# A change to a kernel

A Trainium2 kernel in raw Bass. Each change is traced through the code before it is run; then its result is given, and at the end why.

## The inputs

From the reference program:

~~~python
kernel_name = 'mk_flamingo_gated_d1_seqx_r2_970b48'
~~~

The reference program's inputs, by name, type and shape:

~~~text
x: float32 [2, 2048, 512]
ctx_1024: float32 [2, 77, 512]
mask_BxSxS2_ik0: int32 [2, 2048, 77]
g_xattn: float32 [1]
g_ffn: float32 [1]
L0_xattn_Wq: float32 [512, 512]
L0_xattn_bq: float32 [512]
L0_xattn_Wk: float32 [512, 512]
L0_xattn_bk: float32 [512]
L0_xattn_Wv: float32 [512, 512]
L0_xattn_bv: float32 [512]
L0_xattn_Wo: float32 [512, 512]
L0_xattn_bo: float32 [512]
L0_ffn_gate_w: float32 [8, 512]
L0_ffn_w1: float32 [8, 512, 2048]
L0_ffn_w2: float32 [8, 2048, 512]
~~~

## The kernel

This version passes the check below. Parts that the changes do not touch are left out, as marked.

~~~python
from contextlib import ExitStack
import numpy as np
import concourse.bass as bass
from concourse import mybir
F32 = mybir.dt.float32
F32R = mybir.dt.float32r
BF16 = mybir.dt.bfloat16
I32 = mybir.dt.int32
U32 = mybir.dt.uint32
ALU = mybir.AluOpType
ACT = mybir.ActivationFunctionType
AX = mybir.AxisListType
P = 128
BANK = 512
EPS = 1e-5
MASKED = -1.0e30
BITS = 30
BITS_PER_STEP = 3
CANDS = 2 ** BITS_PER_STEP - 1
STEPS = BITS // BITS_PER_STEP
def wait(eng, sem, value):
    if not isinstance(value, int) or value > 0:
        eng.wait_ge(sem, value)
class Tally:
    def __init__(self, sem):
        self.sem, self.n = sem, 0
    def mark(self, ins):
        ins.then_inc(self.sem, 1)
        self.n += 1
        return self.n
def flamingo_layer(nc, x, ctx_in, mask, g_xattn, g_ffn, Wq, bq, Wk, bk, Wv, bv, Wo, bo, gate_w, w1, w2, out):
    B, S, D = x.shape
    J = ctx_in.shape[1]
    E, _, F = w1.shape
    CAP = 2 * S // E
    KD = D // P
    KF = F // P
    TB = S // P
    NT = B * TB
    Q = 4
    NQ = NT // Q
    QB = NQ // B
    NC = CAP // P
    G = B * E
    BJ = B * J
    JE = J + E
    NV = 5
    SCALE = float(D) ** -0.5
# ... lines 49 to 52 left out
    xn_rows = [nc.dram_tensor(f"xn_rows{b}", [S, D], F32, kind="Internal").ap() for b in range(B)]
# ... lines 54 to 58 left out
    with whole:
        def sem(name):
            return whole.enter_context(nc.semaphore(name))
        def keep(name, shape, dt):
            return whole.enter_context(nc.sbuf_tensor(name, shape, dt))
        bank = [whole.enter_context(nc.psum_tensor(f"bank{i}", [P, BANK], F32)) for i in range(8)]
# ... lines 65 to 73 left out
        def choice(name, dt, shape=(P, TB, E)):
            return chooser.enter_context(nc.sbuf_tensor(name, list(shape), dt))
# ... lines 76 to 106 left out
        def first(name, shape, dt, stack=early):
            return stack.enter_context(nc.sbuf_tensor(name, shape, dt))
# ... lines 109 to 181 left out
        dve_own = sem("dve_own")
# ... lines 183 to 193 left out
        routed = sem("routed")
        added = sem("added")
        logit_out = sem("logit_out")
        x1_out = [sem(f"x1_out{i}") for i in range(2)]
        xn_out = [sem(f"xn_out{i}") for i in range(2)]
# ... lines 199 to 244 left out
        BC = 3 * KD
        needs_in = {"cols": (0, 5 * 16), "ctx": (1, 16), "turn_k": (2, 16), "qk": (3, 16), "turn_v": (4, 16),
                    "turn_o": (5, 16)}
        def wait_evacuated(eng, n):
            eng.wait_ge(prep_act, n // 2 + 1)
            if n >= 1:
                eng.wait_ge(prep_dve, (n + 1) // 2)
        def prep_pe(pe):
            pe.wait_ge(consts, 1)
            for n, (name, i, after) in enumerate(steps):
                bk = bank[n % 2]
                if name in needs_in:
                    which, value = needs_in[name]
# ... lines 258 to 299 left out
                    for c in range(KD):
                        last = pe.matmul(bk[0:J, :], vT[:, c, i * J:(i + 1) * J], woT[:, c, :], start=(c == 0),
                                         stop=(c == KD - 1))
                elif name == "voT":
                    for k in range(KD):
                        last = pe.transpose(bk[:, k * J:(k + 1) * J], vo[0:J, i, k * P:(k + 1) * P],
                                            ident[0:J, 0:J])
                elif name == "vg":
                    for b in range(B):
                        for k in range(KD):
                            last = pe.matmul(bk[0:J, b * E:(b + 1) * E], voT[:, k, b, :], qkc[:, k, b, J:JE],
                                             start=(k == 0), stop=(k == KD - 1))
                last.then_inc(prep_full, 1)
        def prep_out(eng, mine, is_act):
            def copy(dst, src, scale=None, bias=None):
                if is_act:
                    if bias is not None:
                        return eng.activation(dst, src, ACT.Identity, bias=bias)
                    return eng.activation(dst, src, ACT.Copy, scale=1.0 if scale is None else scale)
                if bias is not None:
                    return eng.tensor_scalar(dst, src, bias, None, ALU.add)
                if scale is not None:
                    return eng.tensor_scalar(dst, src, scale, None, ALU.mult)
                return eng.tensor_copy(dst, src)
            for n, (name, i, _) in enumerate(steps):
                if (n % 2 == 0) != is_act:
                    continue
                bk = bank[n % 2]
                eng.wait_ge(prep_full, n + 1)
                if name == "cols":
                    last = copy(cols[:, :], bk[:, 0:BC + KD * E])
                elif name == "ctx":
                    last = copy(ctxT[:, :, i, :], bk[:, 0:KD * J].rearrange("p (k j) -> p k j", k=KD))
                elif name == "turn_k":
                    last = copy(wkT[:, i, :], bk[:, :])
                elif name == "turn_v":
                    last = copy(wvT[:, i, :], bk[:, :])
                elif name == "turn_o":
                    last = copy(woT[:, i, :], bk[:, :])
                elif name in ("kT", "vT"):
                    eng.wait_ge(prep_act, 1)
                    for h in range(2):
                        c = 2 * i + h
                        at = c + (0 if name == "kT" else KD)
                        last = copy((kT if name == "kT" else vT)[:, c, :], bk[:, h * BJ:(h + 1) * BJ],
                                    bias=cols[:, at:at + 1])
                elif name == "cb":
                    last = copy(cb[:, :, :].rearrange("p b j -> p (b j)"), bk[:, 0:BJ], scale=SCALE)
                elif name == "qk":
                    for h in range(2):
                        last = copy(qkg[:, 2 * i + h, :, 0:J],
                                    bk[:, h * BJ:(h + 1) * BJ].rearrange("p (b j) -> p b j", b=B), scale=SCALE)
                    if not is_act:
                        eng.wait_ge(prep_act, 1)
                        for b in range(B):
                            last = copy(qkg[:, :, b, J:JE], cols[:, BC:BC + KD * E].rearrange("p (k e) -> p k e", k=KD))
                elif name == "mean":
                    eng.wait_ge(prep_act, 6)
                    eng.wait_ge(prep_dve, 6)
                    last = eng.tensor_tensor(qkc[:, :, :, :].rearrange("p k b j -> p k (b j)"),
                                             qkg[:, :, :, :].rearrange("p k b j -> p k (b j)"),
                                             bk[:, 0:B * JE].unsqueeze(1).to_broadcast([P, KD, B * JE]), ALU.subtract)
                elif name == "vo":
                    eng.wait_ge(gates_done, 1)
                    eng.wait_ge(consts, 3)
                    eng.tensor_tensor(vo[0:J, i, :], bk[0:J, :], bo_all[:, :], ALU.add).then_inc(vo_sum, 1)
                    eng.wait_ge(vo_sum, i + 1)
                    last = eng.tensor_scalar(vo[0:J, i, :], vo[0:J, i, :], gates[0:J, 0:1], None, ALU.mult)
                elif name == "voT":
                    last = copy(voT[:, :, i, :], bk[:, 0:KD * J].rearrange("p (k j) -> p k j", k=KD))
                elif name == "vg":
                    last = copy(vg[0:J, :, :], bk[0:J, 0:B * E].rearrange("p (b e) -> p b e", b=B))
                last.then_inc(mine, 1)
        turns = []
        for it in range(NQ + 1):
            turns += [("x", it, i) for i in range(Q) if it < NQ]
            turns += [("e", it - 1, 0)] if it >= 1 else []
            turns += [("s", it, 0)] if it < NQ else []
        turn_at = {t: n for n, t in enumerate(turns)}
        T_BANKS = (2, 3, 4)
        O_BANKS = (bank[0], bank[1])
        SC_BANK, VG_BANK, CHOICE_BANK = bank[5], bank[6], bank[7]
        CHOOSE_FROM, PLACES = QB + 1, 4
        def turn_bank(turn):
            return bank[T_BANKS[turn_at[turn] % 3]]
        def pe_bank_free(pe, turn):
            wait(pe, turn_out, turn_at[turn] - 2)
        def attention_pe(pe, between):
            for it in range(NQ + 1):
                q = it
                if q < NQ:
                    pe.wait_ge(x_in[q % 3], 16 * (q // 3 + 1))
                    for i in range(Q):
                        pe_bank_free(pe, ("x", q, i))
                        for k in range(KD):
                            last = pe.transpose(turn_bank(("x", q, i))[:, k * P:(k + 1) * P],
                                                x_s[:, q % 3, i, k * P:(k + 1) * P], ident[:, :])
                        last.then_inc(turned, 1)
                        if i == 1:
                            between(it - 1, 2)
                else:
                    between(it - 1, 2)
                q = it - 1
                if q >= 0:
                    pe.wait_ge(exped, q + 1)
                    pe_bank_free(pe, ("e", q, 0))
                    for i in range(Q):
                        last = pe.transpose(turn_bank(("e", q, 0))[0:J, i * P:(i + 1) * P], ex[:, q % 2, i, :],
                                            ident[:, :])
                    last.then_inc(turned, 1)
                between(it - 1, 3)
                q = it
                if q < NQ:
                    b = q // QB
                    if q == 0:
                        wait_evacuated(pe, 13)
                    pe_bank_free(pe, ("s", q, 0))
                    pe.wait_ge(turn_out, turn_at["x", q, Q - 1] + 1)
                    for k in range(KD):
                        last = pe.matmul(turn_bank(("s", q, 0))[0:JE, :], qkc[:, k, b, :], xT[:, q % 2, k, :],
                                         start=(k == 0), stop=(k == KD - 1))
                        if k == 1:
                            between(it, 0)
                    last.then_inc(turned, 1)
                else:
                    between(it, 0)
                between(it, 1)
                for i in range(Q):
                    q = it - 1
                    if q >= 0:
                        b = q // QB
                        if i == 0:
                            if q == 0:
                                wait_evacuated(pe, len(steps) - 1)
                            pe.wait_ge(turn_out, turn_at["e", q, 0] + 1)
                            wait(pe, logit_out, q)
                        n = Q * q + i
                        wait(pe, added, n - 1)
                        pe.matmul(O_BANKS[n % 2][:, :], eT[:, q % 2, i * P:(i + 1) * P], vo[:, b, :],
                                  start=True, stop=True).then_inc(weighed, 1)
                        last = pe.matmul(VG_BANK[:, i * E:(i + 1) * E], eT[:, q % 2, i * P:(i + 1) * P], vg[:, b, :],
                                         start=True, stop=True)
                        if i == Q - 1:
                            last.then_inc(routed, 1)
                    q = it
                    if i == 0 and q < NQ:
                        pe.wait_ge(turn_out, turn_at["s", q, 0] + 1)
                        wait(pe, sc_ready, q)
                        for t in range(Q):
                            last = pe.transpose(SC_BANK[:, t * JE:(t + 1) * JE], sT[:, q % 2, t * P:(t + 1) * P],
                                                ident[0:JE, 0:JE])
                        last.then_inc(scored, 1)
            for it, place in ((NQ, 2), (NQ, 3), (NQ + 1, 0), (NQ + 1, 1), (NQ + 1, 2), (NQ + 1, 3)):
                between(it, place)
        def attention_act(act):
            def sums(q):
                act.wait_ge(x_in[q % 3], 16 * (q // 3 + 1))
                wait(act, stats1, q)
                for i in range(Q):
                    last = act.activation(spare[:, i, :], x_s[:, q % 3, i, :], ACT.Copy,
                                          accum_out=xsum[:, q % 2, i:i + 1])
                last.then_inc(x_summed, 1)
                act.wait_ge(x_summed, q + 1)
                act.activation(xmean[:, q % 2, :], xsum[:, q % 2, :], ACT.Copy, scale=-1.0 / D).then_inc(mean_ready, 1)
            def squares(q):
                act.wait_ge(mean_ready, q + 1)
                wait(act, normed1, q - 1)
                for i in range(Q):
                    last = act.activation(spare[:, i, :], x_s[:, q % 3, i, :], ACT.Square,
                                          bias=xmean[:, q % 2, i:i + 1], accum_out=xvar[:, q % 2, i:i + 1])
                last.then_inc(stats1, 1)
            sums(0)
            for it in range(NQ + 1):
                q = it
                if q < NQ:
                    for i in range(Q):
                        act.wait_ge(turned, turn_at["x", q, i] + 1)
                        if q >= 2:
                            act.wait_ge(turned, turn_at["s", q - 2, 0] + 1)
                        act.activation(xT[:, q % 2, :, i * P:(i + 1) * P],
                                       turn_bank(("x", q, i))[:, :].rearrange("p (k t) -> p k t", k=KD), ACT.Copy)\
                           .then_inc(turn_out, 1)
                q = it - 1
                if q >= 0:
                    act.wait_ge(turned, turn_at["e", q, 0] + 1)
                    wait(act, routed, q - 1)
                    act.wait_ge(consts, 3)
                    act.activation(eT[0:J, q % 2, :], turn_bank(("e", q, 0))[0:J, :], ACT.Copy).then_inc(turn_out, 1)
                if it == NQ:
                    for f in range(2):
                        weight_high_act(act, 0, f)
                q = it
                if q < NQ:
                    squares(q)
                    act.wait_ge(turned, turn_at["s", q, 0] + 1)
                    wait(act, scored, q - 1)
                    act.activation(sT[:, q % 2, :], turn_bank(("s", q, 0))[0:JE, :], ACT.Copy).then_inc(turn_out, 1)
                    if q + 1 < NQ:
                        sums(q + 1)
                    act.wait_ge(smax_ready, q + 1)
                    if q >= 2:
                        act.wait_ge(turned, turn_at["e", q - 2, 0] + 1)
                        act.wait_ge(added, Q * (q - 1))
                    for i in range(Q):
                        last = act.activation(ex[:, q % 2, i, :], sc[:, q % 2, i, :], ACT.Exp,
                                              bias=smaxn[:, q % 2, i:i + 1], accum_out=rsum[:, q % 2, i:i + 1])
                    last.then_inc(exped, 1)
                if it == CHOOSE_FROM:
                    choice_act(act, 0)
        def attention_pool(pool):
            own = Tally(pool_own)
            def first_deviations(q):
                s = q % 2
                pool.wait_ge(stats1, q + 1)
                own.mark(pool.tensor_scalar(norm1[:, s, 0, :], xvar[:, s, :], 1.0 / D, EPS, ALU.mult, ALU.add))
                pool.wait_ge(pool_own, own.n)
                pool.tensor_tensor(norm1[:, s, 1, :], norm1[:, s, 0, :], powers[:, :], ALU.pow).then_inc(normed1, 1)
            def second_deviations(q):
                mv, nm, s = mv2, norm2, q % 2
                own.mark(pool.tensor_scalar(nm[:, s, 0, :], mv[:, s, :, 1], EPS, None, ALU.add))
                own.mark(pool.tensor_scalar(nm[:, s, 1, :], mv[:, s, :, 0], -1.0, None, ALU.mult))
                pool.wait_ge(pool_own, own.n)
                pool.tensor_tensor(nm[:, s, 2, :], nm[:, s, 0, :], powers[:, :], ALU.pow).then_inc(deviated2, 1)
                pool.wait_ge(deviated2, q + 1)
                own.mark(pool.tensor_tensor(nm[:, s, 3, :], nm[:, s, 1, :], nm[:, s, 2, :], ALU.mult))
                pool.wait_ge(pool_own, own.n)
            def mask_biases(q):
                if q == 0:
                    pool.wait_ge(mask_in, 16)
                    pool.wait_ge(prep_dve, 5)
                wait(pool, sc_ready, q - 1)
                wait(pool, mask_ready, q)
                own.mark(pool.tensor_scalar(mflag[:, :, :], mask_i[:, Q * q:Q * q + Q, :], 0.0, MASKED,
                                            ALU.is_equal, ALU.mult))
                pool.wait_ge(pool_own, own.n)
                pool.tensor_tensor(mbias[:, q % 2, :, :], mflag[:, :, :],
                                   cb[:, q // QB, :].unsqueeze(1).to_broadcast([P, Q, J]), ALU.add)\
                    .then_inc(mask_ready, 1)
            mask_biases(0)
            first_deviations(0)
            for it in range(NQ + 1):
                if it + 1 < NQ:
                    mask_biases(it + 1)
                if it == NQ:
                    for f in range(2):
                        weight_low_pool(pool, 0, f)
                if it == 0:
                    first_deviations(1)
                q = it - 1
                if q >= 0:
                    pool.wait_ge(stats2, q + 1)
                    if q >= 2:
                        pool.wait_ge(logit_out, q - 1)
                        pool.wait_ge(xn_out[q % 2], 16 * (q // 2))
                    second_deviations(q)
                    for i in range(Q):
                        if i == Q // 2 and it + 1 < NQ:
                            first_deviations(it + 1)
                        pool.tensor_scalar(xn2[:, q % 2, i, :], x1[:, q % 2, i, :], norm2[:, q % 2, 2, i:i + 1],
                                           norm2[:, q % 2, 3, i:i + 1], ALU.mult, ALU.add).then_inc(normed2, 1)
        def attention_dve(dve, own, between):
            def step(ins):
                own.mark(ins)
                dve.wait_ge(dve_own, own.n)
            def logits_out(q):
                s = q % 2
                dve.wait_ge(routed, q + 1)
                step(dve.tensor_tensor(lg1[:, 0, :, :], VG_BANK[:, 0:Q * E].rearrange("p (i e) -> p i e", i=Q),
                                       rinv[:, s, :].unsqueeze(2).to_broadcast([P, Q, E]), ALU.mult))
                step(dve.tensor_tensor(lg1[:, 1, :, :], lg1[:, 0, :, :], xg1[:, s, :, :], ALU.add))
                dve.wait_ge(deviated2, q + 1)
                dve.tensor_tensor(logits[:, q // QB, (q % QB) * Q:(q % QB) * Q + Q, :], lg1[:, 1, :, :],
                                  norm2[:, s, 2, :].unsqueeze(2).to_broadcast([P, Q, E]), ALU.mult)\
                   .then_inc(logit_out, 1)
            def weigh(q, i):
                n = Q * q + i
                if i == 0:
                    dve.wait_ge(exped, q + 1)
                    step(dve.reciprocal(rinv[:, q % 2, :], rsum[:, q % 2, :]))
                    if q >= 2:
                        dve.wait_ge(x1_out[q % 2], 16 * (q // 2))
                        dve.wait_ge(normed2, Q * (q - 1))
                dve.wait_ge(weighed, n + 1)
                dve.scalar_tensor_tensor(out=x1[:, q % 2, i, :], in0=O_BANKS[n % 2][:, :],
                                         scalar=rinv[:, q % 2, i:i + 1], in1=x_s[:, q % 3, i, :],
                                         op0=ALU.mult, op1=ALU.add).then_inc(added, 1)
            for it in range(NQ + 2):
                for place in (0, 1):
                    between(it, place)
                if it >= 2:
                    logits_out(it - 2)
                if 0 <= it - 1 < NQ:
                    weigh(it - 1, 0)
                q = it
                if q < NQ:
                    bk = SC_BANK[:, 0:Q * JE].rearrange("p (i j) -> p i j", i=Q)
                    dve.wait_ge(scored, q + 1)
                    dve.wait_ge(normed1, q + 1)
                    dve.wait_ge(mask_ready, q + 1)
                    if q >= 1:
                        dve.wait_ge(exped, q)
                    own.mark(dve.tensor_copy(xg1[:, q % 2, :, :], bk[:, :, J:JE]))
                    for i in range(Q):
                        last = dve.scalar_tensor_tensor(out=sc[:, q % 2, i, :], in0=bk[:, i, 0:J],
                                                        scalar=norm1[:, q % 2, 1, i:i + 1],
                                                        in1=mbias[:, q % 2, i, :], op0=ALU.mult, op1=ALU.add)
                        own.mark(last) if i < Q - 1 else last.then_inc(sc_ready, 1)
                    dve.wait_ge(sc_ready, q + 1)
                    dve.wait_ge(dve_own, own.n)
                    step(dve.tensor_reduce(smax[:, q % 2, :], sc[:, q % 2, :, :], AX.X, ALU.max))
                    dve.tensor_scalar(smaxn[:, q % 2, :], smax[:, q % 2, :], -1.0, None, ALU.mult)\
                       .then_inc(smax_ready, 1)
                q = it - 1
                if 0 <= q < NQ:
                    for i in range(1, Q):
                        weigh(q, i)
                between(it, 2)
                if 0 <= q < NQ:
                    if q >= 1:
                        dve.wait_ge(stats2, q)
                    for i in range(Q):
                        dve.wait_ge(added, Q * q + i + 1)
                        own.mark(dve.bn_stats(st2[:, i, :], x1[:, q % 2, i, :]))
                    dve.wait_ge(dve_own, own.n)
                    for i in range(Q):
                        last = dve.bn_aggr(mv2[:, q % 2, i, :], st2[:, i, :])
                        own.mark(last) if i < Q - 1 else last.then_inc(stats2, 1)
                between(it, 3)
        def attention_over(eng):
            eng.wait_ge(logit_out, NQ)
            for i in range(2):
                eng.wait_ge(x1_out[i], 16 * (NQ // 2))
                eng.wait_ge(xn_out[i], 16 * (NQ // 2))
        NE = TB * E
        N_PIECES = STEPS + 3
        def flat(t):
            return t[:, :, :].rearrange("p t e -> p (t e)")
        def over_tiles(t):
            return t.unsqueeze(1).to_broadcast([P, TB, E])
        def tile_counts(dve, dst, flags):
            with nc.allow_low_precision(reason="counts up to 16"):
                return dve.tensor_reduce(dst, flags, AX.X, ALU.add)
        def choice_act(act, b):
            act.wait_ge(pdiff, b + 1)
            act.activation(flat(pexp), flat(prob), ACT.Exp).then_inc(pexped, 1)
        def choice_dve(dve, own, b, piece):
            def step(ins):
                own.mark(ins)
                dve.wait_ge(dve_own, own.n)
            over_e = [pstat[:, i, :].unsqueeze(2).to_broadcast([P, TB, E]) for i in range(3)]
            if piece == 0:
                dve.wait_ge(logit_out, QB * (b + 1))
                lg = logits[:, b, :, :]
                step(dve.tensor_reduce(pstat[:, 0, :], lg, AX.X, ALU.max))
                dve.tensor_tensor(prob[:, :, :], lg, over_e[0], ALU.subtract).then_inc(pdiff, 1)
                own.mark(dve.memset(found[:, 0, CANDS, :], 0.0))
                dve.wait_ge(pexped, b + 1)
                step(dve.tensor_reduce(pstat[:, 1, :], pexp[:, :, :], AX.X, ALU.add))
                step(dve.reciprocal(pstat[:, 2, :], pstat[:, 1, :]))
                step(dve.tensor_tensor(prob[:, :, :], pexp[:, :, :], over_e[2], ALU.mult))
            if 1 <= piece <= STEPS:
                s = piece - 1
                dve.wait_ge(bit_total, b * STEPS + s + 1)
                step(dve.scalar_tensor_tensor(out=found[:, s % 2, 0:CANDS, :],
                                              in0=CHOICE_BANK[:, 0:CANDS * E].rearrange("p (c e) -> p c e", c=CANDS),
                                              scalar=float(CAP), in1=cand[:, :, :].bitcast(F32),
                                              op0=ALU.is_ge, op1=ALU.mult))
                step(dve.tensor_reduce(found[:, 1 - s % 2, CANDS, :], found[:, s % 2, :, :].rearrange("p c e -> p e c"),
                                       AX.X, ALU.max))
            thr = found[:, STEPS % 2, CANDS, :]
            if piece < STEPS:
                s = piece
                step(dve.tensor_tensor(cand[:, :, :], bit_table[:, s, :, :].to_broadcast([P, CANDS, E]),
                                       found[:, s % 2, CANDS, :].bitcast(I32).unsqueeze(1).to_broadcast([P, CANDS, E]),
                                       ALU.bitwise_or))
                reach = dve.tensor_tensor(atleast[:, :, :, :],
                                          prob[:, :, :].unsqueeze(1).to_broadcast([P, CANDS, TB, E]),
                                          cand[:, :, :].bitcast(F32).unsqueeze(2).to_broadcast([P, CANDS, TB, E]),
                                          ALU.is_ge)
                if b == 0:
                    reach.then_inc(bit_count, 1)
                else:
                    step(reach)
                if b == 1:
                    tile_counts(dve, count[:, :, :], atleast[:, :, :, :].rearrange("p c t e -> p c e t"))\
                        .then_inc(bit_count, 1)
            elif piece == STEPS:
                step(dve.tensor_tensor(above[:, :, :], prob[:, :, :], over_tiles(thr), ALU.is_gt))
                step(dve.tensor_tensor(tied[:, :, :], prob[:, :, :], over_tiles(thr), ALU.is_equal))
                tile_counts(dve, count[:, 0, :], above[:, :, :].rearrange("p t e -> p e t")).then_inc(pick_in, 1)
                vals = values[:, b, :, :, :]
                step(dve.tensor_scalar(prob[:, :, :], prob[:, :, :], gates[:, 1:2], None, ALU.mult))
                step(dve.tensor_copy(vals[:, :, :, 2], prob[:, :, :]))
                step(dve.tensor_tensor(pexp[:, :, :], prob[:, :, :], vals[:, :, :, 2], ALU.subtract))
                step(dve.tensor_copy(vals[:, :, :, 3], pexp[:, :, :]))
            elif piece == STEPS + 1:
                dve.wait_ge(pick_sum, 2 * b + 1)
                step(dve.tensor_scalar(need[:, :], CHOICE_BANK[:, NE:NE + E], -1.0, float(CAP), ALU.mult, ALU.add))
                step(dve.tensor_tensor(fits[:, :, :], CHOICE_BANK[:, 0:NE].rearrange("p (t e) -> p t e", t=TB),
                                       over_tiles(need[:, :]), ALU.is_lt))
                step(dve.tensor_tensor(fits[:, :, :], fits[:, :, :], tied[:, :, :], ALU.mult))
# ... lines 701 to 704 left out
            elif piece == STEPS + 2:
                dve.wait_ge(pick_sum, 2 * b + 2)
                step(dve.tensor_copy(flat(place_i), CHOICE_BANK[:, 0:NE]))
                step(dve.tensor_scalar(flat(part_i), flat(place_i), P - 1, None, ALU.bitwise_and))
                step(dve.tensor_copy(slot_lo[:, b, :, :], part_i[:, :, :]))
# ... lines 710 to 713 left out
        def running_place(pe, flags):
            d, f = CHOICE_BANK[:, 0:NE], flat(flags)
            for s in range(1, TB):
                pe.matmul(d[:, s * E:], ones_m[:, :], f[:, 0:(TB - s) * E], start=(s == 1), stop=False,
                          skip_group_check=True)
            return pe.matmul(d, below_m[:, :], f, start=False, stop=True, skip_group_check=True)
        def choice_pe(pe, b, piece):
            if piece < STEPS:
                if b == 0 and piece == 0:
                    pe.wait_ge(consts, CONSTS)
                pe.wait_ge(bit_count, b * STEPS + piece + 1)
                total = CHOICE_BANK[:, 0:CANDS * E]
                if b == 0:
                    for t in range(TB):
# ... lines 728 to 733 left out
            elif piece == STEPS:
                pe.wait_ge(pick_in, 2 * b + 1)
                running_place(pe, tied)
                pe.matmul(CHOICE_BANK[:, NE:NE + E], ones_m[:, :], count[:, 0, :], start=True, stop=True)\
                  .then_inc(pick_sum, 1)
            elif piece == STEPS + 1:
                pe.wait_ge(pick_in, 2 * b + 2)
                running_place(pe, chosen).then_inc(pick_sum, 1)
        def beside_attention(do):
            def between(it, place):
                at = (it - CHOOSE_FROM) * PLACES + place - 2
                if 0 <= at < N_PIECES:
                    do(0, at)
            return between
        H_BANKS = (bank[4], bank[5])
        Y_BANKS = (bank[0], bank[1], bank[2], bank[3])
        X_BANKS, SLOT_BANK = (bank[6], bank[7]), bank[7]
        LAG = 2
        AHEAD = 3
        def hidden_pe(pe, e, b, f, inside=None):
            n = e * 2 * KF + b * KF + f
            if f == 0:
                pe.wait_ge(x_split, (e * 2 + b + 1) * NC)
            if b == 0:
                pe.wait_ge(w1_low, e * KF + f + 1)
            wait(pe, h_act, n - 1)
            for k in range(KD):
                for part, xpart in ((W1_HIGH, xTh), (W1_HIGH, xTl), (W1_LOW, xTh)):
                    last = pe.matmul(H_BANKS[f % 2][:, :], weights[:, f, part, k * P:(k + 1) * P],
                                     xpart[:, b, k, :],
                                     start=(k == 0 and part == W1_HIGH and xpart is xTh),
                                     stop=(k == KD - 1 and part == W1_LOW))
                if k == 1 and inside is not None:
                    choice_pe(pe, 1, inside)
            last.then_inc(h_sum, 1)
# ... lines 769 to 784 left out
        def slots_pe(pe, g):
            pe.wait_ge(hot, g + 1)
            for t in range(TB):
                last = pe.matmul(SLOT_BANK[:, 0:NC * NV], onehot[:, t, :],
                                 carried[:, t, :, :].rearrange("p c v -> p (c v)"),
                                 start=(t == 0), stop=(t == TB - 1))
            last.then_inc(slots_sum, 1)
        def tokens_pe(pe, g, c):
            pe.wait_ge(gathered[c], (g + 1) * 16)
            wait(pe, x_split, g * NC + c - 1)
            for k in range(KD):
                last = pe.transpose(X_BANKS[c % 2][:, k * P:(k + 1) * P], xg[:, c, k * P:(k + 1) * P], ident[:, :])
            last.then_inc(x_turned, 1)
        def hot_dve(dve, g, e, b):
            wait(dve, slots_sum, g)
            lo = slot_lo[:, b, :, bass.ds(e, 1)] if not isinstance(e, int) else slot_lo[:, b, :, e:e + 1]
            hi = slot_hi[:, b, :, bass.ds(e, 1)] if not isinstance(e, int) else slot_hi[:, b, :, e:e + 1]
            va = values[:, b, :, bass.ds(e, 1), :] if not isinstance(e, int) else values[:, b, :, e:e + 1, :]
            dve.tensor_tensor(onehot[:, :, :], iota_slot[:, :].unsqueeze(1).to_broadcast([P, TB, P]),
                              lo.to_broadcast([P, TB, P]), ALU.is_equal)
            dve.tensor_tensor(blockhot[:, :, :], iota_block[:, :].unsqueeze(1).to_broadcast([P, TB, NC]),
                              hi.to_broadcast([P, TB, NC]), ALU.is_equal).then_inc(slots_own, 1)
            dve.wait_ge(slots_own, g * 4 + 1)
            dve.tensor_tensor(carried[:, :, :, :], blockhot[:, :, :].unsqueeze(3).to_broadcast([P, TB, NC, NV]),
                              va.to_broadcast([P, TB, NC, NV]), ALU.mult).then_inc(hot, 1)
        def slots_dve(dve, g, e, b):
            dve.wait_ge(slots_sum, g + 1)
            dve.tensor_copy(got[:, :, :], SLOT_BANK[:, 0:NC * NV].rearrange("p (c v) -> p c v", c=NC))\
               .then_inc(slots_own, 1)
            dve.wait_ge(slots_own, g * 4 + 2)
            dve.tensor_tensor(slot_gate[:, b, 0, :], got[:, :, 3], got[:, :, 4], ALU.add).then_inc(slots_own, 1)
            dve.wait_ge(slots_own, g * 4 + 3)
            dve.tensor_tensor(slot_gate[:, b, 1, :], got[:, :, 2], slot_gate[:, b, 0, :], ALU.add)\
               .then_inc(slots_own, 1)
            for c in range(NC):
                wait(dve, scattered[c], (g - 1) * 16)
            row = dve.scalar_tensor_tensor(out=slot_row[:, b, :], in0=got[:, :, 0], scalar=float(P),
                                           in1=got[:, :, 1], op0=ALU.mult, op1=ALU.add)
            if b == 0:
                row.then_inc(slots_ready, 1)
            else:
                row.then_inc(row_ready, 1)
                dve.wait_ge(row_ready, e + 1)
                dve.tensor_scalar(slot_source[:, :], slot_row[:, b, :], float(-b * S), None, ALU.add)\
                   .then_inc(slots_ready, 1)
        def split_tokens_dve(dve, g, b, c):
            dve.wait_ge(x_turned, g * NC + c + 1)
            src = X_BANKS[c % 2][:, :].rearrange("p (k t) -> p k t", k=KD)
            high, low = xTh[:, b, :, c * P:(c + 1) * P], xTl[:, b, :, c * P:(c + 1) * P]
            dve.tensor_copy(high, src).then_inc(x_high, 1)
            dve.wait_ge(x_high, g * NC + c + 1)
            dve.tensor_tensor(low, src, high.bitcast(F32), ALU.subtract).then_inc(x_split, 1)
        def split_hidden_dve(dve, e, b, f):
            n = e * 2 * KF + b * KF + f
            dve.wait_ge(h_act, n + 1)
            wait(dve, y_sum, n - 1)
            dve.tensor_copy(hh[:, f % 2, :], hf[:, f % 2, :]).then_inc(h_high, 1)
            dve.wait_ge(h_high, n + 1)
            dve.tensor_tensor(hl[:, f % 2, :], hf[:, f % 2, :], hh[:, f % 2, :].bitcast(F32), ALU.subtract)\
               .then_inc(h_split, 1)
        def gelu_act(act, e, b, f):
            n = e * 2 * KF + b * KF + f
            act.wait_ge(h_sum, n + 1)
            wait(act, h_split, n - 1)
            act.activation(hf[:, f % 2, :], H_BANKS[f % 2][:, :], ACT.Gelu).then_inc(h_act, 1)
        def output_rows(eng, e, b, c, done):
            g = e * 2 + b
            eng.wait_ge(y_sum, e * 2 * KF + (b + 1) * KF)
            wait(eng, scattered[c], g * 16)
            gate = slot_gate[:, b, 1, c:c + 1]
            if eng is nc.scalar:
                ins = eng.activation(y[:, c, :], Y_BANKS[c][:, :], ACT.Copy, scale=gate)
            else:
                ins = eng.tensor_scalar(y[:, c, :], Y_BANKS[c][:, :], gate, None, ALU.mult)
            ins.then_inc(done, 1)
        def weight_high_act(act, e, f):
            n = e * KF + f
            used = (e - 1) * 2 * KF + KF + f + 1
            wait(act, h_sum, used)
            wait(act, y_sum, used)
            act.wait_ge(w1_in[f % 2], e * (KF // 2) * 16 + (f // 2 + 1) * 16)
            act.activation(weights[:, f, W1_HIGH, :], raw1[:, f % 2, :, :].rearrange("p k f -> p (k f)"), ACT.Copy).then_inc(w1_high, 1)
            act.wait_ge(w2_in[f % 2], e * (KF // 2) * 16 + (f // 2 + 1) * 16)
            act.activation(weights[:, f, W2_HIGH, :], raw2[:, f % 2, :], ACT.Copy).then_inc(w2_high, 1)
        def weight_low_pool(pool, e, f):
            n = e * KF + f
            pool.wait_ge(w1_high, n + 1)
            pool.tensor_tensor(weights[:, f, W1_LOW, :], raw1[:, f % 2, :, :].rearrange("p k f -> p (k f)"),
                               weights[:, f, W1_HIGH, :].bitcast(F32), ALU.subtract)\
                .then_inc(w1_low, 1)
            pool.wait_ge(w2_high, n + 1)
            pool.tensor_tensor(weights[:, f, W2_LOW, :], raw2[:, f % 2, :], weights[:, f, W2_HIGH, :].bitcast(F32),
                               ALU.subtract)\
                .then_inc(w2_low, 1)
        def gather_pool(pool, g, b, c):
            pool.wait_ge(slots_ready, g + 1)
            wait(pool, x_turned, (g - 1) * NC + c + 1)
            if isinstance(g, int) and g == 0:
                for i in range(2):
                    pool.wait_ge(xn_out[i], 16 * (QB // 2))
            pool.sem_inc(gathers, 1)
            source = slot_row[:, 0, c:c + 1] if b == 0 else slot_source[:, c:c + 1]
            pool.indirect_dma_start(xg[:, c, :], None, xn_rows[b],
                                    bass.IndirectOffsetOnAxis(ap=source, axis=0))\
                .then_inc(gathered[c], 16)
        def scatter_pool(pool, e, b, c):
            g = e * 2 + b
            done, at = (y_act, c) if c < 2 else (y_dve, c - 2)
            pool.wait_ge(done, g * 2 + at + 1)
            for other in range(NC):
                wait(pool, scattered[other], g * 16)
            pool.sem_inc(scatters, 1)
            pool.indirect_dma_start(out_rows, bass.IndirectOffsetOnAxis(ap=slot_row[:, b, c:c + 1], axis=0),
                                    y[:, c, :], None, compute_op=ALU.add).then_inc(scattered[c], 16)
        USUAL = (1, 3, (4, 6, 8, 10), (6, 8, 10, 12))
        FIRST = (10, 11, (11, 11, 12, 12), (13, 14, 14, 15))
        def next_group(e, b):
            return (e, 1) if b == 0 else (e + 1, 0)
        def plan(e, b):
            return FIRST if isinstance(e, int) and e == 0 and b == 0 else USUAL
        def choice_pieces(e, b, f):
            if isinstance(e, int) and e == 0 and b == 0 and f >= 0:
                pairs = N_PIECES - 1 - FIRST[0]
                first = 1 + f + min(f, pairs)
                return [n for n in range(first, first + (2 if f < pairs else 1)) if n < N_PIECES]
            return []
        def new_weights(e, b, f, final):
            if isinstance(e, int) and e == 0 and b == 0:
                return [(0, f + AHEAD)] if f + AHEAD < KF else []
            if b == 0 and f < LAG and not (isinstance(e, int) and e == 0):
                return [(e, KF - LAG + f)]
            if b == 1 and f >= LAG and not final:
                return [(e + 1, f - LAG)]
            return []
        def expert_pe(pe, e, final):
            for b in range(B):
                end = final and b == B - 1
                ne, nb = next_group(e, b)
                g = e * 2 + b + 1
                hot_at, slots_at, gather_at, turn_at_f = plan(e, b)
                for f in range(KF):
                    late, soon = (choice_pieces(e, b, f - 1) + [None, None])[1], (choice_pieces(e, b, f) + [None])[0]
                    if f + 1 < KF:
                        hidden_pe(pe, e, b, f + 1, late)
                    if not end and f == slots_at:
                        slots_pe(pe, g)
                    for c in range(NC):
                        if not end and turn_at_f[c] == f:
                            tokens_pe(pe, g, c)
                    if f + 1 == KF and not end:
                        hidden_pe(pe, ne, nb, 0)
                    output_pe(pe, e, b, f, soon)
        def expert_dve(dve, own, e, final):
            for b in range(B):
# ... lines 939 to 942 left out
                for f in range(KF):
# ... lines 944 to 949 left out
                    if not end:
                        if f == hot_at:
                            hot_dve(dve, g, ne, nb)
                        if f == slots_at:
                            slots_dve(dve, g, ne, nb)
                        for c in range(NC):
                            if turn_at_f[c] == f:
# ... lines 957 to 974 left out
        def expert_pool(pool, e, final):
            for b in range(B):
# ... lines 977 to 979 left out
                hot_at, slots_at, gather_at, turn_at_f = plan(e, b)
                for f in range(KF):
                    for chunk in new_weights(e, b, f, final):
                        weight_low_pool(pool, *chunk)
                    for c in range(NC):
                        if not end and gather_at[c] == f:
                            gather_pool(pool, g, nb, c)
                for c in range(NC):
                    scatter_pool(pool, e, b, c)
        def load_weights(sp, e, f):
            n = e * KF + f
            wait(sp, w1_low, n - 1)
            sp.dma_start(raw1[:, f % 2, :, :], w1_v[e, :, :, f * P:(f + 1) * P] if isinstance(e, int) else
                         w1_v[bass.ds(e, 1), :, :, f * P:(f + 1) * P].rearrange("o p k f -> (o p) k f"))\
              .then_inc(w1_in[f % 2], 16)
            wait(sp, w2_low, n - 1)
            sp.dma_start(raw2[:, f % 2, :], w2_v[e, :, f, :] if isinstance(e, int) else
                         w2_v[bass.ds(e, 1), :, f, :].rearrange("o p d -> (o p) d"))\
              .then_inc(w2_in[f % 2], 16)
        CONSTS = 5 + CANDS
        @block.sync
        def _(sp):
            small = [(bias_rows[0:KD, :], bk.rearrange("(c p) -> c p", p=P)),
                     (bias_rows[KD:2 * KD, :], bv.rearrange("(c p) -> c p", p=P)),
                     (bias_rows[2 * KD:3 * KD, :], bq.rearrange("(c p) -> c p", p=P)),
                     (bo_all[:, :], bo.rearrange("(a d) -> a d", a=1).to_broadcast([J, D])),
                     (gate_raw[:, :], gate_w)]
            sp.dma_start(raw_k[:, :, :], Wk.rearrange("(c p) e -> p c e", p=P)).then_inc(lin[2], 16)
            for dst, src in small:
                sp.dma_start(dst, src).then_inc(lin[0], 16)
            sp.dma_start(ctx_raw[:, :, :], ctx_in.rearrange("b j d -> j b d")).then_inc(lin[1], 16)
            sp.dma_start(x_s[:, 0, :, :], x_q[0]).then_inc(x_in[0], 16)
            sp.dma_start(raw_q[:, :, :], Wq.rearrange("(c p) e -> p c e", p=P)).then_inc(lin[3], 16)
            sp.dma_start(raw_v[:, :, :], Wv.rearrange("(c p) e -> p c e", p=P)).then_inc(lin[4], 16)
            sp.dma_start(x_s[:, 1, :, :], x_q[1]).then_inc(x_in[1], 16)
            sp.dma_start(raw_o[:, :, :], Wo.rearrange("(c p) e -> p c e", p=P)).then_inc(lin[5], 16)
            sp.dma_start(mask_i[:, :, :], mask_v).then_inc(mask_in, 16)
            sp.dma_start(x_s[:, 2, :, :], x_q[2]).then_inc(x_in[2], 16)
            for q in range(NQ):
                sp.wait_ge(added, Q * q + Q)
                sp.dma_start(out_q[q], x1[:, q % 2, :, :]).then_inc(x1_out[q % 2], 16)
                if q + 3 < NQ:
                    sp.dma_start(x_s[:, q % 3, :, :], x_q[q + 3]).then_inc(x_in[q % 3], 16)
                elif q + 3 < NQ + 2:
                    load_weights(sp, 0, q + 3 - NQ)
                sp.wait_ge(normed2, Q * q + Q)
                sp.dma_start(xn_q[q // QB][q % QB], xn2[:, q % 2, :, :]).then_inc(xn_out[q % 2], 16)
            for f in range(2, KF):
                load_weights(sp, 0, f)
            with sp.Fori(1, E) as e:
                for f in range(KF):
                    load_weights(sp, e, f)
            for c in range(NC):
                sp.wait_ge(scattered[c], 16 * G)
        @block.gpsimd
        def _(pool):
            pool.dma_start(gates_raw[:, 0:1], g_xattn.rearrange("(a o) -> a o", o=1).to_broadcast([P, 1]))\
                .then_inc(lin[6], 16)
            pool.dma_start(gates_raw[:, 1:2], g_ffn.rearrange("(a o) -> a o", o=1).to_broadcast([P, 1]))\
                .then_inc(lin[6], 16)
            pool.memset(ident[:, :], 0.0).then_inc(pool_start, 1)
            pool.memset(powers[:, :], -0.5).then_inc(pool_start, 1)
            pool.memset(vo[:, :, :], 0.0).then_inc(pool_start, 1)
            pool.memset(vg[:, :, :], 0.0).then_inc(pool_start, 1)
            pool.wait_ge(pool_start, 1)
            pool.affine_select(out=ident[:, :], in_=ident[:, :], compare_op=ALU.not_equal, fill=1.0, base=0,
                               pattern=[[-1, P]], channel_multiplier=1).then_inc(consts, 1)
            pool.memset(mean_m[:, :], 1.0 / D).then_inc(consts, 1)
            pool.wait_ge(pool_start, 4)
            pool.memset(eT[:, :, :], 0.0).then_inc(consts, 1)
            pool.memset(ones_m[:, :], 1.0).then_inc(consts, 1)
            pool.memset(below_m[:, :], 1.0).then_inc(pool_start, 1)
            for c in range(CANDS):
                pool.memset(bit_table[:, 0, c, :], (c + 1) << (BITS - BITS_PER_STEP)).then_inc(consts, 1)
            pool.wait_ge(pool_start, 5)
            pool.affine_select(out=below_m[:, :], in_=below_m[:, :], compare_op=ALU.is_gt, fill=0.0, base=0,
                               pattern=[[1, P]], channel_multiplier=-1).then_inc(consts, 1)
            pool.iota(vrow_i[:, :], pattern=[[1, NT]], base=0, channel_multiplier=0).then_inc(iotas, 1)
            pool.iota(vpar_i[:, :], pattern=[[1, 1]], base=0, channel_multiplier=1).then_inc(iotas, 1)
            pool.iota(iota_i[:, :], pattern=[[1, P]], base=0, channel_multiplier=0).then_inc(iotas, 1)
            attention_pool(pool)
            for c in range(NC):
                gather_pool(pool, 0, 0, c)
            attention_over(pool)
            for f in range(2, AHEAD):
                weight_low_pool(pool, 0, f)
            expert_pool(pool, 0, False)
            with pool.Fori(1, E - 1) as e:
                expert_pool(pool, e, False)
            expert_pool(pool, E - 1, True)
        @block.scalar
        def _(act):
            act.wait_ge(lin[6], 32)
            act.activation(gates[:, :], gates_raw[:, :], ACT.Tanh).then_inc(gates_done, 1)
            prep_out(act, prep_act, True)
            attention_act(act)
            choice_act(act, 1)
            act.activation(spare_gate[:, :], gates[:, 0:1], ACT.Gelu)
            attention_over(act)
            for f in range(2, AHEAD):
                weight_high_act(act, 0, f)
            gelu_act(act, 0, 0, 0)
            expert_act(act, 0, False)
            with act.Fori(1, E - 1) as e:
                expert_act(act, e, False)
            expert_act(act, E - 1, True)
        @block.vector
        def _(dve):
            own = Tally(dve_own)
            prep_out(dve, prep_dve, False)
            dve.wait_ge(iotas, 3)
            for b in range(B):
                own.mark(dve.tensor_copy(values[:, b, :, :, 0],
                                         vrow_i[:, b * TB:(b + 1) * TB].unsqueeze(2).to_broadcast([P, TB, E])))
                own.mark(dve.tensor_copy(values[:, b, :, :, 1],
                                         vpar_i[:, 0:1].unsqueeze(2).to_broadcast([P, TB, E])))
            own.mark(dve.tensor_copy(iota_slot[:, :], iota_i[:, :]))
            own.mark(dve.tensor_scalar(iota_block[:, :], iota_i[:, 0:NC], 1.0, None, ALU.add))
            dve.wait_ge(consts, CONSTS)
            for s in range(1, STEPS):
                own.mark(dve.tensor_scalar(bit_table[:, s, :, :], bit_table[:, 0, :, :], BITS_PER_STEP * s, None,
                                           ALU.logical_shift_right))
            attention_dve(dve, own, beside_attention(lambda b, n: choice_dve(dve, own, b, n)))
            hot_dve(dve, 0, 0, 0)
            slots_dve(dve, 0, 0, 0)
            choice_dve(dve, own, 1, 0)
            for c in range(NC):
                split_tokens_dve(dve, 0, 0, c)
            attention_over(dve)
            split_hidden_dve(dve, 0, 0, 0)
            expert_dve(dve, own, 0, False)
            with dve.Fori(1, E - 1) as e:
                expert_dve(dve, None, e, False)
            expert_dve(dve, None, E - 1, True)
        @block.tensor
        def _(pe):
            prep_pe(pe)
            attention_pe(pe, beside_attention(lambda b, n: choice_pe(pe, b, n)))
            slots_pe(pe, 0)
            for c in range(NC):
                tokens_pe(pe, 0, c)
            hidden_pe(pe, 0, 0, 0, 0)
            expert_pe(pe, 0, False)
            with pe.Fori(1, E - 1) as e:
                expert_pe(pe, e, False)
            expert_pe(pe, E - 1, True)
INPUTS = ["x", "ctx_1024", "mask_BxSxS2_ik0", "g_xattn", "g_ffn", "L0_xattn_Wq", "L0_xattn_bq", "L0_xattn_Wk",
          "L0_xattn_bk", "L0_xattn_Wv", "L0_xattn_bv", "L0_xattn_Wo", "L0_xattn_bo", "L0_ffn_gate_w", "L0_ffn_w1",
          "L0_ffn_w2"]
def kernel(**inputs):
    import concourse.bacc as bacc
    from concourse.bass_utils import run_bass_kernel_spmd
    nc = bacc.Bacc("TRN2", target_bir_lowering=False, num_devices=1)
    arrays, args = {}, []
    for name in INPUTS:
        a = np.ascontiguousarray(inputs[name])
        arrays[f"in_{name}"] = a
        args.append(nc.dram_tensor(f"in_{name}", a.shape, mybir.dt.from_np(a.dtype), kind="ExternalInput").ap())
    shape = inputs["x"].shape
    args.append(nc.dram_tensor("layer_out", shape, F32, kind="ExternalOutput").ap())
    flamingo_layer(nc, *args)
    r = run_bass_kernel_spmd(nc, [arrays], core_ids=[0])
    return r.results[0]["layer_out"]
~~~

## The check

Each version is built for the chip and then run in the instruction-level simulator with its race detector on. The run must end, and the outputs must be finite and agree with the reference within bounds. A version can fail by a data race, a semaphore race, a deadlock, NaN or inf, wrong values, a read of memory that it has not written, or a refusal by the build. The simulator fills memory that was never written with NaN and refuses most reads of bytes that still belong to an earlier tile.

## Change 1, to the kernel above

~~~diff
--- before.py
+++ after.py
@@ -543,6 +543,8 @@
                 if it == NQ:
                     for f in range(2):
                         weight_low_pool(pool, 0, f)
+                    for c in range(NC):
+                        gather_pool(pool, 0, 0, c)
                 if it == 0:
                     first_deviations(1)
                 q = it - 1
@@ -614,6 +616,9 @@
                     for i in range(1, Q):
                         weigh(q, i)
                 between(it, 2)
+                if it == NQ:
+                    hot_dve(dve, 0, 0, 0)
+                    slots_dve(dve, 0, 0, 0)
                 if 0 <= q < NQ:
                     if q >= 1:
                         dve.wait_ge(stats2, q)
@@ -1058,8 +1063,6 @@
             pool.iota(vpar_i[:, :], pattern=[[1, 1]], base=0, channel_multiplier=1).then_inc(iotas, 1)
             pool.iota(iota_i[:, :], pattern=[[1, P]], base=0, channel_multiplier=0).then_inc(iotas, 1)
             attention_pool(pool)
-            for c in range(NC):
-                gather_pool(pool, 0, 0, c)
             attention_over(pool)
             for f in range(2, AHEAD):
                 weight_low_pool(pool, 0, f)
@@ -1100,8 +1103,6 @@
                 own.mark(dve.tensor_scalar(bit_table[:, s, :, :], bit_table[:, 0, :, :], BITS_PER_STEP * s, None,
                                            ALU.logical_shift_right))
             attention_dve(dve, own, beside_attention(lambda b, n: choice_dve(dve, own, b, n)))
-            hot_dve(dve, 0, 0, 0)
-            slots_dve(dve, 0, 0, 0)
             choice_dve(dve, own, 1, 0)
             for c in range(NC):
                 split_tokens_dve(dve, 0, 0, c)
~~~

### Trace

1. The diff, hunk by hunk.
 - attention_pool: at `it == NQ`, after `weight_low_pool`, the four `gather_pool(pool, 0, 0, c)` calls are inserted. They touch slots_ready, xn_out, gathers, gathered[c], xg, slot_row and xn_rows[0].
 - attention_dve: at `it == NQ`, after `between(it, 2)`, `hot_dve(dve,0,0,0)` and `slots_dve(dve,0,0,0)` are inserted. They touch slot_lo, slot_hi, values, iota_slot, iota_block, onehot, blockhot, carried, got, slot_gate, slot_row, SLOT_BANK (bank 7), hot, slots_own, slots_sum and slots_ready.
 - gpsimd block: the gathers after `attention_pool(pool)` are removed.
 - vector block: the hot and slots calls after `attention_dve` are removed. `choice_dve(dve, own, 1, 0)` now follows attention directly.

2. Sizes. The note "counts up to 16" suggests TB = 16, so with B = 2, NT = 32, NQ = 8, QB = 4, CHOOSE_FROM = 5 and N_PIECES = 13. `between(8, 2)` gives at = 3*4+2-2 = 12, the last choice piece. slot_lo is written there, before the new hot_dve. Lines 710 to 713 of choice_dve are left out; they sit in this same piece, so the order against hot_dve is that of the original.

3. Does DVE wait for ever on `dve.wait_ge(slots_sum, 1)`? PE reaches `slots_pe(pe, 0)` after attention_pe. Its last trip, it = 8 with q = 7, needs `logit_out` 7, which `logits_out(6)` gives at the start of DVE it = 8, and `added` up to 30, given by `weigh(7, ...)` before the new lines. The trailing `between` calls reach piece 12 at most, for which the printed choice_pe branches do nothing. slots_pe then waits hot 1, which hot_dve supplies. No cycle here.

4. Does Pool wait for ever on slots_ready? Before it = 8, Pool has finished second_deviations(6), so deviated2 = 7, which `logits_out(6)` needs, and normed2 = 28. `weigh(7, 0)` needs normed2 >= 24. The slots chain needs nothing from Pool's later work on q = 7. `xn_out[i] >= 16 * (QB // 2)` = 32 is met by stores q = 0..3, which SP issues after normed2 up to 16. No hang.

5. Could xn_out reach 32 through a later store? Store 4 needs xn2 rewritten, and Pool waits `xn_out[q % 2], 16 * (q // 2)` before that, so store 2 is complete. That wait closes the question.

6. Bank 7: the slots_pe matmuls overwrite CHOICE_BANK. DVE's last printed read, `flat(place_i)`, is a `step` with a wait, and hot comes after it. slots_dve reads bank 7 before slots_ready, so tokens_pe c = 1 is ordered after that read through the gather.

7. Bank 6: `X_BANKS = (bank[6], bank[7])` and `VG_BANK = bank[6]`. Who still reads VG_BANK when the first token transpose writes it? `logits_out(7)` runs at DVE it = 9, because of `if it >= 2: logits_out(it - 2)`, and reads `VG_BANK[:, 0:Q * E]`. Before the change, hot_dve and slots_dve came after all of attention_dve, so slots_ready, and hence gathered[0], implied that this read had been done.

8. After the change, slots_ready is raised in it = 8, ahead of bn_stats, bn_aggr and `logits_out(7)`. Pool then issues the gathers. PE in `tokens_pe(pe, 0, 0)` waits `gathered[0]` 16 and `x_split` at 0*NC+0-1 = -1, which emits no wait. It then transposes into `X_BANKS[0]`, all KD*P columns of bank 6, including the Q*E logit columns.

9. Does some other wait order PE behind `logits_out(7)`? PE's last logit_out wait is 7, for q = 7; logit_out 8 is not waited for on PE before tokens_pe. `hot` 1 and `slots_sum` also precede `logits_out(7)`. The DVE read waits only `routed` 8, which lies before the transposes on PE. Neither side is tied to the other, so a PE write and a DVE read of the same bytes of bank 6 are unordered. The Trainium skill's PSUM page says the hardware does not arbitrate when TensorE writes and VectorE reads one bank and quadrant together; it raises a collision error. If the transposes land first, the q = 7 logits would be token data.

10. The remaining places. slot_row and xg: the gather reads slot_row after slots_ready, which its last write carries. Token transpose c = 2 waits x_split 1, produced on DVE after attention, so only c = 0 is exposed. Whether new buffers share SBUF with lg1 or st2 cannot be told, since the allocations are left out.

11. Weighing: no deadlock appears, the new operands are the same instructions as before, and the unordered access to bank 6 exists on every schedule because no semaphore path covers it. The race detector should report it ahead of any wrong logits. The forecast is a data race between the c = 0 token transpose and the last VG_BANK read.

Verdict before the run: it fails with a data race (chance of passing: 4 in 100).

### Result

The version failed with a data race.

~~~text
PsumBankConflict: PSUM bank conflict (core 0): PE WRITE(bank6) and the earlier DVE READ(bank6) both use PSUM bank 6, partitions 0-31, and nothing orders them: the earlier instruction is DVE instruction #288 and engine PE is only synchronized with DVE instructions through #279.
Prior Instruction I-2858 : DVE TensorTensor wait:S[routed]>=8 out=[dt.float32@lg1_set:[[64, 128], [1, 32]]] in=[dt.float32@bank6_set:[[512, 128], [1, 32]], dt.float32@rinv_set+4:[[8, 128], [1, 4], [0, 8]]] op=AluOpType.mult  update:S[dve_own]++1
Current Instruction I-4704 :  PE Matmult wait:S[gathered0]>=16 out=[dt.float32@bank6_set:[[512, 128], [1, 128]]] in=[dt.float32@ident_set:[[128, 128], [1, 128]], dt.float32@xg_set:[[2048, 128], [1, 128]]] start_tensor_calc=True stop_tensor_calc=True is_transpose=True tile_size=(128, 128) tile_position=(0, 0) 
~~~

## Trying a fix

Steps 7 to 9 found it: DVE #288, waiting `routed` 8, is the `logits_out(7)` read of bank 6; PE, synchronized through #279, transposes on `gathered0` 16. PE needs `logit_out` NQ, placed after `slots_pe`, since DVE needs `slots_sum` before `logits_out(7)`.

~~~diff
--- before.py
+++ after.py
@@ -1118,4 +1118,5 @@
             attention_pe(pe, beside_attention(lambda b, n: choice_pe(pe, b, n)))
             slots_pe(pe, 0)
+            pe.wait_ge(logit_out, NQ)
             for c in range(NC):
                 tokens_pe(pe, 0, c)
~~~

The eighth `logit_out` follows a `step` that waits for the bank 6 read, so every token transpose comes after it. `slots_pe` still runs first, and Pool's gathers need only `slots_ready`, so `deviated2` 8 and `logits_out(7)` remain reachable. No later increment of `logit_out` exists to race. The failing run had already passed the moved slot work and first gather; the remaining risk is a hidden conflict in later token work or left-out lines. Chance of passing: 88 in 100.

The patched version passed the check.

The run confirms that `logit_out` NQ on PE orders the first token transpose behind the bank 6 read and brings no deadlock; the patched version was not run on a chip. It cures the fault. The gathers do not need only `slots_ready`, as the paragraph before the run has it: in group 0 they also wait for `xn_out` 32 on both semaphores, which step 4 showed to be met, so the argument against a hang stands. The early slot work and gathers stay; the overlap of the transposes of token blocks 0 and 1 with `logits_out(7)` is given up, although block 1 goes to bank 7. The printed code shows no other place to mend.

## Why change 1 failed

A bank handed to a new role on another engine, in a quadrant that both roles use, needs a wait, on the new writer's side, that follows the old role's last access, or a draining barrier of both engines between them; a semaphore raised before that access cannot serve. Here the order of the calls had given that wait: before the change, `hot_dve` and `slots_dve` followed all of attention_dve, so gathered data implied that the logits had been read.

A chip is exposed too: the Trainium skill's PSUM page says such overlap raises PSUM_COLLISION and spoils the read, and an earlier transpose would replace the logits. Whether timing makes them meet was not tried on a chip.

The trace in hindsight. Steps 7 to 9 decided it, and they hold. Step 2 inferred TB = 16 from a note; `xg_set` stepping 2048 with KD*P = 512 gives NC = 4, CAP = 512 and, with E = 8, S = 2048, so TB = 16 holds, and at = 12 is right. Steps 2 and 10 leaned on left-out lines (710 to 713, and the allocations), and said so. The failing run reached the transpose of token block 0, and the patched version ran to its end, which agrees with steps 3 and 4, where no hang was found. Its pass also showed no fault in the simulator from the left-out lines.

To carry over. When work is moved ahead of the end of a phase, list every PSUM bank that its consumers reuse, and check that the last access of each bank's old role by another engine still precedes a semaphore that the new writer waits for.
